# A change to a kernel

A Trainium2 kernel in raw Bass. Each change is traced through the code before it is run; then its result is given, and at the end why.

## The inputs

From the reference program:

~~~python
kernel_name = 'mk_conv_attn_hybrid_d4_conv_nhwc384_r4_16881e'
~~~

The reference program's inputs, by name, type and shape:

~~~text
x: float32 [16, 16, 16, 96]
L0_conv_ln1_w: float32 [96]
L0_conv_ln1_b: float32 [96]
L0_conv_qkv_w: float32 [96, 288]
L0_conv_qkv_b: float32 [288]
L0_conv_proj_w: float32 [96, 96]
L0_conv_proj_b: float32 [96]
L0_conv_rpb_table: float32 [225, 12]
L0_conv_ln2_w: float32 [96]
L0_conv_ln2_b: float32 [96]
L0_conv_mlp_w1: float32 [96, 384]
L0_conv_mlp_b1: float32 [384]
L0_conv_mlp_w2: float32 [384, 96]
L0_conv_mlp_b2: float32 [96]
L1_conv_n1_g: float32 [96]
L1_conv_n1_b: float32 [96]
L1_conv_w_in: float32 [96, 192]
L1_conv_b_in: float32 [192]
L1_conv_k_conv: float32 [3, 3, 1, 192]
L1_conv_on_g: float32 [192]
L1_conv_on_b: float32 [192]
L1_conv_w_out: float32 [192, 96]
L1_conv_b_out: float32 [96]
L1_conv_n2_g: float32 [96]
L1_conv_n2_b: float32 [96]
L1_conv_w1: float32 [96, 384]
L1_conv_b1: float32 [384]
L1_conv_w2: float32 [384, 96]
L1_conv_b2: float32 [96]
L2_attn_Wqkv: float32 [96, 1152]
L2_attn_Wproj: float32 [384, 96]
L2_attn_bproj: float32 [96]
L2_ffn_W1: float32 [384, 96]
L2_ffn_b1: float32 [384]
L2_ffn_W2: float32 [96, 384]
L2_ffn_b2: float32 [96]
L3_attn_Wk: float32 [96, 96]
L3_attn_Wq: float32 [96, 96]
L3_attn_Wv: float32 [96, 96]
L3_attn_Wp: float32 [96, 96]
L3_attn_bp: float32 [96]
L3_ffn_gate_w: float32 [96, 4]
L3_ffn_gate_b: float32 [4]
L3_ffn_w1: float32 [4, 96, 384]
L3_ffn_b1: float32 [4, 384]
L3_ffn_w2: float32 [4, 384, 96]
L3_ffn_b2: float32 [4, 96]
~~~

## The kernel

This version passes the check below. Parts that the changes do not touch are left out, as marked.

~~~python
from contextlib import ExitStack
import numpy as np
import concourse.bass as bass
from concourse import mybir
F32 = mybir.dt.float32
BF16 = mybir.dt.bfloat16
ALU = mybir.AluOpType
ACT = mybir.ActivationFunctionType
AX = mybir.AxisListType
P = 128
IMAGES = 16
SIDE = 16
# ... lines 13 to 34 left out
def after(eng, sem, count):
    if not isinstance(count, int) or count > 0:
        eng.wait_ge(sem, count)
# ... lines 38 to 112 left out
def statistics(dve, k, s, n, count, first=0, unrolled=True):
    alone(dve, k)
    dve.wait_ge(s["x"], n + 1)
    after(dve, s["mv"], n)
    for t in range(count):
        last = dve.bn_stats(k.stats[:, first + t, :], k.X[:, bass.ds(n * count + t, 1), :])
    last.then_inc(s["bn"], 1)
    alone(dve, k)
    dve.wait_ge(s["bn"], n + 1)
    if unrolled:
        for t in range(count):
            last = dve.bn_aggr(k.MV[:, n * count + t, :], k.stats[:, first + t, :])
        last.then_inc(s["mv"], 1)
        return
    for t in range(count):
        last = dve.bn_aggr(k.aggr[:, t, :], k.stats[:, t, :])
    last.then_inc(s["ag"], 1)
    dve.wait_ge(s["ag"], n + 1)
    dve.tensor_copy(tiles_of(k.MV, n * count, count), k.aggr[:, 0:count, :]).then_inc(s["mv"], 1)
def add_and_stats(dve, k, s, n, count, new, replace=False):
    add_new(dve, k, s, n, count, new, replace)
    statistics(dve, k, s, n, count)
# ... lines 135 to 155 left out
    k.hT = [sb(f"hT{i}", [C, 512]) for i in range(2)]
# ... lines 157 to 294 left out
            image_stats(dve, k, s, i)
        dve.wait_ge(s["bvwp"], 1)
        dve.tensor_tensor(k.bp0[:], bank[2][:, 0:C], bp0[:], ALU.add).then_inc(s["bp"], 1)
        yield
    return Stage(gpsimd, tensor, scalar, vector, sync)
def image_stats(dve, k, s, i):
    dve.wait_ge(s[f"x{i // 4}"], 16 * 2 * WS)
    after(dve, s["mv"], i)
    for t in range(2):
        last = dve.bn_stats(k.stats[:, 6 + t, :], k.X[:, 2 * i + t, None, :])
    last.then_inc(s["bn"], 1)
    dve.wait_ge(s["bn"], i + 1)
    for t in range(2):
        last = dve.bn_aggr(k.MV[:, 2 * i + t, :], k.stats[:, 6 + t, :])
    last.then_inc(s["mv"], 1)
def mlp_in_pieces(k, bank, ctx, prefix, w, prev):
    s = k.sems(prefix, LN_SEMS + "T hT up gelu down")
    steps = TILES // 4
    G = k.sb(f"{prefix}_G", [P, KH, 512], F32, ctx)
    def gpsimd(pool):
        for i in range(IMAGES):
            pool.wait_ge(prev["mv"], i + 1)
            t = 4 + 2 * (i % 2)
            normalise(pool, k, s, i, 2, k.Y[i // 2 % 2][:, t:t + 2, :], w["b2"], i // 2 - 1, 2 * i)
            yield
        count, bias = k.next_norm
        pool.wait_ge(s["mv"], 1)
        normalise(pool, k, s, IMAGES, count, k.Y[0][:, 0:count, :], bias, steps, 0)
        yield
    def tensor(pe):
        for m in range(steps):
            pe.wait_ge(s["y"], 2 * m + 2)
            after(pe, s["x"], m)
            for t in range(4):
                last = pe.transpose(bank[0:C, t * P:(t + 1) * P], k.Y[m % 2][:, 4 + t, :], k.ident[:])
            last.then_inc(s["T"], 1)
            yield
            pe.wait_ge(s["hT"], m + 1)
            for j in range(KH):
                if j:
                    pe.wait_ge(s["gelu"], KH * m + j)
                pe.matmul(bank[:], w["w1"][:, j * P:(j + 1) * P], k.hT[m % 2][:], start=True, stop=True).then_inc(s["up"], 1)
                yield
            pe.wait_ge(s["gelu"], KH * (m + 1))
            for t in range(4):
                for j in range(KH):
                    last = pe.matmul(bank[:, t * C:(t + 1) * C], G[:, j, t * P:(t + 1) * P], w["w2"][:, j, :], start=(j == 0), stop=(j == KH - 1))
                if t == 1:
                    yield
            last.then_inc(s["down"], 1)
            yield
    def scalar(act):
        for m in range(steps):
            after(act, s["down"], m)
            for j in range(KH):
                act.wait_ge(s["up"], KH * m + j + 1)
                act.activation(G[:, j, :], bank[:], ACT.Gelu, bias=w["b1"][:, j:j + 1]).then_inc(s["gelu"], 1)
                yield
    def vector(dve):
        for m in range(steps):
            dve.wait_ge(s["T"], m + 1)
            after(dve, s["up"], KH * (m - 1))
            dve.tensor_scalar(k.hT[m % 2][:], bank[0:C, :], w["g"][:], w["b"][:], ALU.mult, ALU.add).then_inc(s["hT"], 1)
            yield
            if m:
                statistics(dve, k, s, m - 1, 4, 2)
                yield
            dve.wait_ge(s["down"], m + 1)
            dve.wait_ge(s["xb"], 2 * m + 2)
            add_new(dve, k, s, m, 4, bank[:, 0:4 * C].rearrange("p (t c) -> p t c", t=4))
            yield
        statistics(dve, k, s, steps - 1, 4, 2)
        yield
    return Stage(gpsimd, tensor, scalar, vector)
def window_attention(k, bank, begin):
    nc = k.nc
    s = k.sems("wa", LN_SEMS + "late init pad bq T hT qk q kx vp v sc add mx sub exp pt pte av rec a oT oTe pj")
    with ExitStack() as ctx:
        def sb(name, shape, dt=F32):
            return k.sb("wa_" + name, shape, dt, ctx)
# ... lines 375 to 382 stand in the diff
        qT = [sb(f"q{i}", [C, TOK]) for i in range(2)]
        kx = [sb(f"kx{i}", [C, G4, TOK]) for i in range(2)]
        vb = [sb(f"vb{i}", [P, 4, H0 // 2, 2 * D0 + 2]) for i in range(4)]
        S = [sb(f"s{i}", [P, H0, WTOK]) for i in range(4)]
        mx = [sb(f"mx{i}", [P, H0, 1]) for i in range(4)]
        PT = [sb(f"pt{i}", [P, 2, 3, P]) for i in range(2)]
        rec = sb("rec", [P, H0 // 2, 2, 1])
        A = [sb(f"a{i}", [P, 2, C]) for i in range(2)]
        AT = sb("at", [C, TOK])
        scale = float(D0) ** -0.5
        with nc.Block() as block:
            @block.sync
            def _(sp):
                begin.sync(sp)
                for dst, src in k.late:
                    sp.dma_start(dst, src, allow_slow_non_contiguous=True).then_inc(s["late"], 16)
                sp.wait_ge(s["late"], 16 * len(k.late))
            @block.gpsimd
            def _(pool):
                run = begin.gpsimd(pool)
                next(run)
                def norm(n):
                    pool.wait_ge(k.sem["set"]["mv"], n + 1)
                    if n == 0:
                        pool.wait_ge(k.sem["set"]["bp"], 1)
                    normalise(pool, k, s, n, 2, k.Y[n % 2][:, 0:2, :], k.bp0, n - 1, 0 if n == 0 else None)
                norm(0)
                pool.tensor_scalar(bqs[:], k.bq0[:], scale, 0.0, ALU.mult, ALU.add).then_inc(s["bq"], 1)
                norm(1)
# ... lines 412 to 421 stand in the diff
                    if u < HALVES:
                        pool.wait_ge(s["mx"], u + 1)
                        x = S[u % 4]
                        pool.tensor_tensor(x[:], x[:], mx[u % 4][:].broadcast_to([P, H0, WTOK]), ALU.subtract).then_inc(s["sub"], 1)
                for _ in behind:
                    pass
            @block.tensor
            def _(pe):
# ... lines 430 to 436 stand in the diff
                def queries_keys(n):
                    pe.wait_ge(s["hT"], n + 1)
                    after(pe, s["v"], n)
                    h = h2[n % 2][:, :, 0, :]
                    pe.matmul(bank[1][0:C, 0:TOK], k.wqkv0[:, 0:C], h, start=True, stop=True)
                    pe.matmul(bank[1][0:C, TOK:2 * TOK], k.wqkv0[:, C:2 * C], h, start=True, stop=True).then_inc(s["qk"], 1)
                def values(n):
                    pe.wait_ge(s["q"], n + 1)
                    for w in range(4):
                        last = pe.matmul(bank[1][:, w * C:(w + 1) * C], h2[n % 2][:, w, :, :].rearrange("p i k -> p (i k)"), k.wqkv0[:, 2 * C:3 * C], start=True, stop=True)
                    last.then_inc(s["vp"], 1)
                def scores(u):
                    n, t = u // 2, u % 2
                    if t == 0:
                        pe.wait_ge(s["q"], n + 1)
                    after(pe, s["add"], u)
                    if u < BEHIND:
                        keep_warm(pe, k, bank[3][:])
                    for w in range(2):
                        o = (2 * t + w) * WTOK
                        for g in range(3):
                            rows = slice(32 * g, 32 * g + 32)
                            last = pe.matmul(bank[3 + g][w * WTOK:(w + 1) * WTOK, 0:G4 * WTOK], qT[n % 2][rows, o:o + WTOK],
                                             kx[n % 2][rows, :, o:o + WTOK], start=True, stop=True)
                    last.then_inc(s["sc"], 1)
                def probs_t(u, b):
                    pe.wait_ge(s["exp"], u + 1)
                    after(pe, s["pte"], 2 * u + b)
                    for j in range(3):
                        h = 2 * (3 * b + j)
                        last = pe.transpose(bank[2][:, j * P:(j + 1) * P],
                                            S[u % 4][:, h:h + 2, :].rearrange("p h k -> p (h k)"), k.ident[:])
                    last.then_inc(s["pt"], 1)
# ... lines 470 to 476 stand in the diff
                    for j in range(H0 // 2):
                        for w in range(2):
                            last = pe.matmul(bank[7][w * WTOK:(w + 1) * WTOK, j * 18:(j + 1) * 18],
                                             PT[u % 2][:, j // 3, j % 3, w * WTOK:(w + 1) * WTOK], vb[n % 4][:, 2 * t + w, j, :],
                                             start=True, stop=True)
# ... lines 482 to 488 stand in the diff
                def project(n):
                    pe.wait_ge(s["oTe"], n + 1)
                    for t in range(2):
                        last = pe.matmul(bank[0][:, t * C:(t + 1) * C], AT[:, t * P:(t + 1) * P], k.wp0[:], start=True, stop=True)
                    last.then_inc(s["pj"], 1)
                begin.tensor(pe)
                keep_warm(pe, k, bank[3][:], 16)
                pe.wait_ge(s["pad"], 1)
                pe.wait_ge(k.sem["set"]["pad"], 1)
                behind = later.tensor(pe)
                for u in range(FIRST, LAST + 1):
                    n, odd = u // 2, u % 2 == 1
                    r = (u - BEHIND) % 4 if u >= BEHIND else None
                    if u == BEHIND:
# ... lines 503 to 528 stand in the diff
            def _(act):
                def pt_out(u, b):
                    act.wait_ge(s["pt"], 2 * u + b + 1)
                    if b == 0:
                        after(act, s["av"], u - 1)
                    act.activation(PT[u % 2][:, b, :, :], bank[2][:, 0:384].rearrange("p (j q) -> p j q", j=3), ACT.Copy).then_inc(s["pte"], 1)
                def exps(u):
                    act.wait_ge(s["sub"], u + 1)
                    act.activation(S[u % 4][:], S[u % 4][:], ACT.Exp).then_inc(s["exp"], 1)
                def out_t(n):
                    act.wait_ge(s["oT"], n + 1)
                    after(act, s["pj"], n)
                    act.activation(AT[:], bank[0][0:C, 0:TOK], ACT.Copy).then_inc(s["oTe"], 1)
                def tokens(n):
                    act.wait_ge(s["T"], n + 1)
                    after(act, s["vp"], n - 1)
                    act.activation(h2[n % 2][0:C], bank[0][0:C, 0:TOK].rearrange("p (v k) -> p v k", v=4)[:, :, None, :].broadcast_to([C, 4, 2, WTOK]),
                                   ACT.Identity, bias=k.b1[:], scale=k.g1[:]).then_inc(s["hT"], 1)
                def queries(n):
                    act.wait_ge(s["kx"], n + 1)
                    after(act, s["sc"], 2 * n - 2)
                    act.activation(qT[n % 2][:], bank[1][0:C, 0:TOK], ACT.Identity, bias=bqs[:], scale=scale).then_inc(s["q"], 1)
                def values(n):
                    act.wait_ge(s["vp"], n + 1)
                    after(act, s["av"], 2 * n - 6)
                    for half in range(2):
                        rows = slice(half * WTOK, (half + 1) * WTOK)
                        src = bank[1][rows, 0:4 * C].rearrange("p (v j i d) -> p v j i d", v=4, i=2, d=D0)
                        last = act.activation(vb[n % 4][rows, :, :, half * D0:(half + 1) * D0], src[:, :, :, half, :], ACT.Copy)
                    last.then_inc(s["v"], 1)
                begin.scalar(act)
                act.wait_ge(s["bq"], 1)
                act.wait_ge(s["pad"], 1)
                behind = later.scalar(act)
                for u in range(FIRST, LAST + 1):
                    n, odd = u // 2, u % 2 == 1
                    r = (u - BEHIND) % 4 if u >= BEHIND else None
                    if u == BEHIND:
# ... lines 567 to 584 stand in the diff
                        queries(n + 1)
                    if not odd and n + 2 < IMAGES:
# ... lines 587 to 592 stand in the diff
                    n, t = u // 2, u % 2
                    dve.wait_ge(s["av"], u + 1)
                    if t == 0:
                        after(dve, s["oT"], n - 1)
                    o = bank[7][:, 0:108].rearrange("p (j c) -> p j c", c=18)
                    dve.reciprocal(rec[:], o[:, :, 16:18, None]).then_inc(s["rec"], 1)
                    dve.wait_ge(s["rec"], u + 1)
                    dve.tensor_tensor(A[n % 2][:, t, :].rearrange("p (j i d) -> p j i d", j=H0 // 2, i=2),
                                      o[:, :, 0:16].rearrange("p j (i d) -> p j i d", i=2),
                                      rec[:].broadcast_to([P, H0 // 2, 2, D0]), ALU.mult).then_inc(s["a"], 1)
                def residual(n):
                    dve.wait_ge(s["pj"], n + 1)
                    dve.wait_ge(s["xb"], n + 1)
                    add_new(dve, k, s, n, 2, bank[0][:, 0:2 * C].rearrange("p (t c) -> p t c", t=2))
                def keys_by_head(n):
                    dve.wait_ge(s["qk"], n + 1)
                    after(dve, s["sc"], 2 * n - 2)
                    dve.scalar_tensor_tensor(out=kx[n % 2][:], in0=bank[1][0:C, None, TOK:2 * TOK].broadcast_to([C, G4, TOK]),
                                             scalar=k.bk0[:], in1=k.headmask[:, :, None].broadcast_to([C, G4, TOK]),
                                             op0=ALU.add, op1=ALU.mult).then_inc(s["kx"], 1)
                def biased_scores(u):
                    x = S[u % 4]
                    dve.wait_ge(s["sc"], u + 1)
                    if u == 0:
                        dve.wait_ge(k.sem["set"]["bias"], 1)
                    after(dve, s["pt"], 2 * u - 6)
                    dve.tensor_tensor(x[:].rearrange("p (g j) k -> p g (j k)", g=3), k.banks[:, 3:6, 0:G4 * WTOK],
                                      k.bias0[:].rearrange("p (g j) k -> p g (j k)", g=3), ALU.add).then_inc(s["add"], 1)
                    dve.wait_ge(s["add"], u + 1)
                    dve.tensor_reduce(mx[u % 4][:, :, 0], x[:], AX.X, ALU.max).then_inc(s["mx"], 1)
                run = begin.vector(dve)
                next(run)
                for t in vb:
                    last = dve.memset(t[:], 0.0)
                last.then_inc(s["init"], 1)
                dve.wait_ge(s["init"], 1)
                for t in vb:
                    dve.memset(t[0:WTOK, :, :, 2 * D0:2 * D0 + 1], 1.0)
                    dve.memset(t[WTOK:P, :, :, 2 * D0 + 1:2 * D0 + 2], 1.0)
                for t in h2:
                    last = dve.memset(t[C:P], 0.0)
                last.then_inc(s["pad"], 1)
                next(run)
                behind = later.vector(dve)
                for u in range(FIRST, LAST + 1):
                    n, odd = u // 2, u % 2 == 1
# ... lines 639 to 656 stand in the diff
                    pass
def mlp(k, bank, prefix, w):
    nc = k.nc
    s = k.sems(prefix, LN_SEMS + "T hT up gelu down")
    steps = TILES // 4
    with ExitStack() as ctx:
        G = [k.sb(f"{prefix}_G{i}", [P, KH, 512], F32, ctx) for i in range(2)]
        with nc.Block() as block:
            @block.gpsimd
            def _(pool):
                k.clear_retired()
                def body(n, slot, first):
                    normalise(pool, k, s, n, 4, k.Y[slot][:, 0:4, :], w["b2"], n - 1)
                pairs(pool, steps, body)
                next_first_step(pool, k, s, steps)
            @block.tensor
            def _(pe):
                def down(n, slot):
                    pe.wait_ge(s["gelu"], KH * (n + 1))
                    after(pe, s["x"], n)
                    for t in range(4):
                        for j in range(KH):
                            last = pe.matmul(bank[7][:, t * C:(t + 1) * C], G[slot][:, j, t * P:(t + 1) * P], w["w2"][:, j, :],
                                             start=(j == 0), stop=(j == KH - 1))
                    last.then_inc(s["down"], 1)
                def body(n, slot, first):
                    pe.wait_ge(s["y"], n + 1)
                    after(pe, s["hT"], n)
                    for t in range(4):
                        last = pe.transpose(bank[6][0:C, t * P:(t + 1) * P], k.Y[slot][:, t, :], k.ident[:])
                    last.then_inc(s["T"], 1)
                    if not first:
                        down(n - 1, 1 - slot)
                    pe.wait_ge(s["hT"], n + 1)
                    after(pe, s["gelu"], KH * (n - 1))
                    for j in range(KH):
                        pe.matmul(bank[3 * slot + j][:], w["w1"][:, j * P:(j + 1) * P], k.hT[slot][:], start=True, stop=True).then_inc(s["up"], 1)
                pairs(pe, steps, body)
                down(steps - 1, 1)
            @block.scalar
            def _(act):
                def body(n, slot, first):
                    after(act, s["down"], n - 1)
                    for j in range(KH):
                        act.wait_ge(s["up"], KH * n + j + 1)
                        act.activation(G[slot][:, j, :], bank[3 * slot + j][:], ACT.Gelu, bias=w["b1"][:, j:j + 1]).then_inc(s["gelu"], 1)
                pairs(act, steps, body)
            @block.vector
            def _(dve):
                def residual(n):
                    dve.wait_ge(s["down"], n + 1)
                    dve.wait_ge(s["xb"], n + 1)
                    add_new(dve, k, s, n, 4, bank[7][:, 0:4 * C].rearrange("p (t c) -> p t c", t=4))
                    statistics(dve, k, s, n, 4, unrolled=False)
                def body(n, slot, first):
                    dve.wait_ge(s["T"], n + 1)
                    after(dve, s["up"], KH * (n - 1))
                    dve.tensor_scalar(k.hT[slot][:], bank[6][0:C, :], w["g"][:], w["b"][:], ALU.mult, ALU.add).then_inc(s["hT"], 1)
                    if not first:
                        residual(n - 1)
                pairs(dve, steps, body)
                residual(steps - 1)
def raster(t, y):
    return t.rearrange("p (y i v c) -> p y v i c", y=2, i=WS, v=2)[:, y]
def conv_mixer(k, bank):
    nc = k.nc
    s = k.sems("cm", LN_SEMS + "z T hT in p taps acc1 conv ct loc mix bn2 ag2 va2 rs2 z2 zT zTe out diag init")
    with ExitStack() as ctx:
        def sb(name, shape, dt=F32):
            return k.sb("cm_" + name, shape, dt, ctx)
        NARROW = CI - P
        part = (P, NARROW)
        grid = [sb(f"g{i}", [P, 2, GRID, GRID]) for i in range(2)]
        acc = [sb(f"acc{i}", [P, TOK]) for i in range(2)]
        acc1 = sb("accb", [P, TOK])
        diag = sb("diag", [P, 6, NARROW])
        loc = sb("loc", [P, 2, CI])
        st2, ag2 = sb("st2", [P, 2, 6]), sb("ag2", [P, 2, 2])
        v2, r2 = sb("v2", [P, 2, 1]), sb("r2", [P, 2, 1])
        Z = sb("z", [P, 2, CI])
        ZT = sb("zT", [P, 2, 2, P])
        with nc.Block() as block:
# ... lines 739 to 895 left out
            def _(dve):
# ... lines 897 to 913 left out
                def residual(n):
                    dve.wait_ge(s["out"], n + 1)
                    dve.wait_ge(s["xb"], n + 1)
                    add_and_stats(dve, k, s, n, 2, bank[6][:, 0:2 * C].rearrange("p (t c) -> p t c", t=2), replace=True)
                def body(n, slot, first, last):
# ... lines 919 to 921 left out
                    for tap in range(9):
                        if tap == 5 and n >= 2:
                            residual(n - 2)
# ... lines 925 to 937 left out
                residual(IMAGES - 2)
                norm2(IMAGES - 1)
                norm2b(IMAGES - 1)
                residual(IMAGES - 1)
# ... lines 942 to 952 left out
def full_attention(k, bank):
    nc = k.nc
    s = k.sems("fa", LN_SEMS + "sum total mean centre less sign init pad T hT pj e sc nm zt aug st exp av otr rec nrm ote out")
    with ExitStack() as ctx:
# ... lines 957 to 972 left out
        with nc.Block() as block:
# ... lines 974 to 989 left out
            def _(pe):
# ... lines 991 to 1040 left out
                def project(m, j, b):
                    if j == 0:
                        pe.wait_ge(s["hT"], m + 1)
                    if j < 4:
                        for i in range(2):
                            w = (k.wq2 if j < 2 else k.wk2)[:, 2 * (j % 2) + i, :, :].rearrange("c h d -> c (h d)")
                            last = pe.matmul(bank[b][:, i * TOK:(i + 1) * TOK], w, k.hT[m % 2][:, 0:TOK], start=True, stop=True)
                    else:
                        last = pe.matmul(bank[b][:, 0:H2 * D2], k.hT[m % 2][:, (j - 4) * P:(j - 3) * P], k.wv2[:], start=True, stop=True)
                    last.then_inc(s["pj"], 1)
                def work(v):
                    n, p = v // PAIRS2, v % PAIRS2
                    m, fetch = n + 1, n + 1 < IMAGES
                    if p == 0:
                        if fetch:
                            tokens(m)
                        if n < IMAGES:
                            pe.wait_ge(s["e"], 6 * n + 4)
                            project(n, 5, 7)
                    elif p == 1:
                        if fetch:
                            pe.wait_ge(s["e"], 6 * m)
                            project(m, 0, 7)
                        if n >= 1:
                            out(n - 1)
                    elif p == 2 and fetch:
                        pe.wait_ge(s["e"], 6 * m + 1)
                        project(m, 1, 7)
                        after(pe, s["x"], n)
                        project(m, 2, 6)
                    elif p == 3 and fetch:
                        pe.wait_ge(s["e"], 6 * m + 2)
                        project(m, 3, 7)
                        pe.wait_ge(s["e"], 6 * m + 3)
                        project(m, 4, 6)
                tokens(0)
                for j in range(5):
                    project(0, j, (7, 0, 1, 2, 6)[j])
# ... lines 1079 to 1089 left out
            def _(act):
                def exps(v):
                    b = 2 * (v % 2)
                    act.wait_ge(s["st"], v + 1)
                    after(act, s["av"], v - 1)
                    act.activation(E[v % 2][:], k.banks[:, b:b + 2, :].rearrange("p i (c q) -> p i c q", c=2), ACT.Exp).then_inc(s["exp"], 1)
# ... lines 1096 to 1099 left out
                def project(m, j, b):
                    act.wait_ge(s["pj"], 6 * m + j + 1)
                    pair = slice(2 * (j % 2), 2 * (j % 2) + 2)
                    if j == 0:
                        after(act, s["st"], PAIRS2 * (m - 1))
                    if j < 2:
                        act.activation(A[m % 2][:, pair, :], bank[b][:].rearrange("p (a b) -> p a b", a=2), ACT.Copy, scale=scale).then_inc(s["e"], 1)
                    elif j < 4:
                        act.activation(B[m % 2][:, pair, :], bank[b][:].rearrange("p (a b) -> p a b", a=2), ACT.Identity, bias=k.ones2[:]).then_inc(s["e"], 1)
                    else:
                        if j == 4:
                            after(act, s["av"], PAIRS2 * (m - 1))
                        act.activation(V[m % 2][:, j - 4, :, :].rearrange("p h (i d) -> p (h i) d", i=2)[:, :, 0:HALF],
                                       bank[b][:, 0:H2 * D2].rearrange("p (h d) -> p h d", d=HALF), ACT.Copy).then_inc(s["e"], 1)
                act.wait_ge(s["init"], 2)
                tokens(0)
                for j in range(5):
                    project(0, j, (7, 0, 1, 2, 6)[j])
                for v in range(UNITS + 1):
                    n, p = v // PAIRS2, v % PAIRS2
                    m, fetch = n + 1, n + 1 < IMAGES
                    if v >= 1:
                        exps(v - 1)
                    if p == 0:
                        if fetch:
                            tokens(m)
                        if n < IMAGES:
                            project(n, 5, 7)
                    elif p == 1 and fetch:
                        project(m, 0, 7)
                    elif p == 2 and fetch:
                        project(m, 1, 7)
                        project(m, 2, 6)
                    elif p == 3 and fetch:
                        project(m, 3, 7)
                        project(m, 4, 6)
            @block.vector
            def _(dve):
# ... lines 1138 to 1163 left out
                def residual(n):
                    dve.wait_ge(s["out"], n + 1)
                    dve.wait_ge(s["xb"], n + 1)
                    add_new(dve, k, s, n, 2, bank[6][:, 0:2 * C].rearrange("p (t c) -> p t c", t=2))
# ... lines 1168 to 1179 left out
                for v in range(UNITS + 2):
# ... lines 1181 to 1190 left out
                    if p == 1 and n >= 1:
                        residual(n - 1)
                    if p == 2 and n >= 1:
                        statistics(dve, k, s, n - 1, 2)
                    if UNITS - 5 <= v < UNITS:
                        signs(v - UNITS + 5)
                statistics(dve, k, s, IMAGES - 1, 2)
def binary_ffn(k, bank, ctx, nxt):
# ... lines 1199 to 1203 left out
    hT = sb("hT", [C, GT * P])
# ... lines 1205 to 1307 left out
    def vector(dve):
# ... lines 1309 to 1335 left out
        def quantised_output(g):
# ... lines 1337 to 1345 left out
            statistics(dve, k, s, g, GT)
# ... lines 1347 to 1360 left out
def causal_attention(k, bank, ctx, nxt):
# ... lines 1362 to 1404 left out
    def tensor(pe):
# ... lines 1406 to 1472 left out
        def project(m, q, b, i):
            if q == 0 and i == 0:
                pe.wait_ge(s["hT"], 2 * m + 2)
            g = 2 * (q % 3) + i
            w = k.wqv3 if q < 3 else k.wk3
            for j in range(NJ):
                last = pe.matmul(bank[b][strip(j), i * TOK:(i + 1) * TOK], w[:, g, :], k.hT[j // 2][:, j % 2 * TOK:(j % 2 + 1) * TOK],
                                 start=True, stop=True)
            if i == 1:
                last.then_inc(s["ab"], 1)
# ... lines 1483 to 1498 left out
        def out_t(n, half):
            pe.wait_ge(s["oc"], NJ * (n + 1))
            for jj in range(2):
                for t in range(2):
                    last = pe.transpose(bank[6 + half][:, (2 * jj + t) * C:(2 * jj + t + 1) * C], OC[:, 2 * half + jj, t * P:(t + 1) * P], k.ident[0:C, 0:C])
            last.then_inc(s["bt"], 1)
        def work(u, i):
# ... lines 1506 to 1509 left out
            elif slot == 1 and fetch:
                if m == 1 and i == 0:
                    pe.wait_ge(prev["ar2"], GROUPS)
                project(m, 0, 7, i)
            elif slot == 2 and fetch:
                project(m, 1, 5, i)
            elif slot == 3 and fetch:
                project(m, 2, 6, i)
            elif slot == 4 and fetch:
                if i == 0:
                    pe.wait_ge(s["abe"], 6 * m + 1)
                project(m, 3, 7, i)
# ... lines 1522 to 1525 left out
            elif slot == 6 and fetch:
# ... lines 1527 to 1529 left out
                project(m, 4, 5, i)
            elif slot == 7 and write:
                out_t(n - 1, i)
            elif slot == 8 and fetch:
                if i == 0:
                    pe.wait_ge(s["abe"], 6 * m + 5)
                project(m, 5, 5, i)
# ... lines 1537 to 1552 left out
        for q in range(6):
            for i in range(2):
                project(0, q, (2, 3, 4, 5, 0, 1)[q], i)
# ... lines 1556 to 1580 left out
        for i in range(2):
            out_t(NG - 1, i)
        for _ in run:
            pass
    def scalar(act):
        def exps(u):
            act.wait_ge(s["st"], u + 1)
            after(act, s["av"], u // 2 - 1)
            p = u % 2
            act.activation(E[u // 2 % 2][:, 2 * p:2 * p + 2, :], k.banks[:, 2 * p:2 * p + 2, 0:3 * P], ACT.Exp).then_inc(s["exp"], 1)
# ... lines 1591 to 1594 left out
        def project(m, q, b):
            act.wait_ge(s["ab"], 6 * m + q + 1)
            if q in (0, 3):
                after(act, s["st"], UN * (m - 1))
            g = 2 * (q % 3)
            dst = (A if q < 3 else B)[m % 2][:].rearrange("p (t g) -> p g t", g=H3)[:, g:g + 2, :]
            src = bank[b][:].rearrange("p (g t) -> p g t", g=2)
            if q < 3:
                act.activation(dst, src, ACT.Copy, scale=k.rows3[:, 0:1]).then_inc(s["abe"], 1)
            else:
                act.activation(dst, src, ACT.Identity, bias=k.rows3[:, 1:2]).then_inc(s["abe"], 1)
# ... lines 1606 to 1616 left out
        def work(u):
# ... lines 1618 to 1622 left out
            elif slot in (1, 2, 3, 4) and fetch:
                project(m, slot - 1, (7, 5, 6, 7)[slot - 1])
            elif slot == 5 and write:
                out(n - 1)
            elif slot in (6, 8) and fetch:
                project(m, 1 + slot // 2, 5)
# ... lines 1629 to 1633 left out
        for q in range(3):
            project(0, q, (2, 3, 4)[q])
        yield
        for q in range(3, 6):
            project(0, q, (5, 0, 1)[q - 3])
# ... lines 1639 to 1641 left out
        for u in range(UNITS + 2):
            if u >= 2:
                exps(u - 2)
# ... lines 1645 to 1651 left out
    def vector(dve):
# ... lines 1653 to 1667 left out
        def heads_out(step):
            n, h = step // H3, step % H3
            dve.wait_ge(s["av"], step + 1)
            after(dve, s["nrm"], step)
            dve.transpose(T1[:], bank[4][:, 0:TOK]).then_inc(s["otr"], 1)
            dve.wait_ge(s["otr"], step + 1)
            dve.reciprocal(rc[:], blocks1[:, :, 0:1]).then_inc(s["rec"], 1)
            dve.wait_ge(s["rec"], step + 1)
            after(dve, s["ote"], step)
            dve.tensor_tensor(blocks2[:, :, D3:2 * D3], blocks1[:, :, D3:2 * D3],
                              rc[:].broadcast_to([P, TOK // 32, D3]), ALU.mult).then_inc(s["nrm"], 1)
            dve.wait_ge(s["nrm"], step + 1)
            if h == 0:
                after(dve, s["pj"], n - 1)
            dve.transpose(OT[n % 2][:, h * TOK:(h + 1) * TOK], T2[:]).then_inc(s["ote"], 1)
        def residual(n, half):
            dve.wait_ge(s["bt"], 2 * n + half + 1)
            dve.wait_ge(s["xb"], n + 1)
            add_new(dve, k, s, 2 * n + half, 4, bank[6 + half][:, 0:4 * C].rearrange("p (t c) -> p t c", t=4))
# ... lines 1687 to 1692 left out
        for u in range(1, UNITS + 3):
# ... lines 1694 to 1698 left out
            if slot in (8, 9) and n >= 1:
                statistics(dve, k, s, 2 * (n - 1) + slot - 8, 4)
# ... lines 1701 to 1704 left out
            if u % 2 == 0 and u >= 4:
                heads_out(u // 2 - 2)
            if slot == 7 and n >= 1:
                residual(n - 1, 0)
                residual(n - 1, 1)
        for half in range(2):
            residual(NG - 1, half)
        for half in range(2):
            statistics(dve, k, s, 2 * (NG - 1) + half, 4)
# ... lines 1714 to 1716 left out
def experts(k, bank, ctx, out):
# ... lines 1718 to 1816 left out
    def scalar(act):
# ... lines 1818 to 1822 left out
        def exps(n, slot):
            act.wait_ge(s["gate"], GATE * n + 3)
            act.activation(L[slot][:], L[slot][:], ACT.Exp).then_inc(s["exp"], 1)
# ... lines 1826 to 1833 left out
        exps(0, 0)
# ... lines 1835 to 1837 left out
        for n, slot, first, last in order:
            for e in range(EXPERTS):
# ... lines 1840 to 1843 left out
                if e == 2 + first and not last:
                    exps(n + 1, 1 - slot)
# ... lines 1846 to 1924 left out
        k.banks = ctx.enter_context(nc.psum_tensor("bank", [P, 8, 512], F32))
        bank = [k.banks[:, i, :] for i in range(8)]
# ... lines 1927 to 1991 left out
~~~

## The check

Each version is built for the chip and then run in the instruction-level simulator with its race detector on. The run must end, and the outputs must be finite and agree with the reference within bounds. A version can fail by a data race, a semaphore race, a deadlock, NaN or inf, wrong values, a read of memory that it has not written, or a refusal by the build. The simulator fills memory that was never written with NaN and refuses most reads of bytes that still belong to an earlier tile.

## Change 1, to the kernel above

~~~diff
--- before.py
+++ after.py
@@ -375,8 +375,8 @@
         G4 = H0 // 3
         HALVES = 2 * IMAGES
         STEPS = TILES // 4
-        FIRST, LAST = -4, HALVES + 10
-        BEHIND = 11
+        FIRST, LAST = -4, HALVES + 12
+        BEHIND = 13
         later = mlp_in_pieces(k, bank[6], ctx, "ml0", k.mlp0, s)
         bqs = sb("bqs", [C, 1])
         h2 = [sb(f"h2{i}", [P, 4, 2, WTOK]) for i in range(2)]
@@ -412,10 +412,10 @@
                 next(run)
                 norm(2)
                 behind = later.gpsimd(pool)
-                for u in range(HALVES + 7):
-                    if u == 8:
+                for u in range(HALVES + 9):
+                    if u == 10:
                         pool.wait_ge(s["late"], 16 * len(k.late))
-                    if u % 2 == 0 and u >= 8:
+                    if u % 2 == 0 and u >= 10:
                         next(behind)
                     if u % 2 == 1 and u // 2 + 3 < IMAGES:
                         norm(u // 2 + 3)
@@ -430,7 +430,7 @@
                 def tokens_t(n):
                     pe.wait_ge(s["y"], n + 1)
                     after(pe, s["hT"], n)
-                    after(pe, s["x"], n - 4)
+                    after(pe, s["x"], n - 5)
                     for t in range(2):
                         last = pe.transpose(bank[0][0:C, t * P:(t + 1) * P], k.Y[n % 2][:, t, :], k.ident[:])
                     last.then_inc(s["T"], 1)
@@ -470,7 +470,7 @@
                 def attend(u):
                     n, t = u // 2, u % 2
                     after(pe, s["a"], u)
-                    if u < BEHIND - 3:
+                    if u < BEHIND - 4:
                         keep_warm(pe, k, bank[7][:])
                     pe.wait_ge(s["pte"], 2 * u + 2)
                     pe.wait_ge(s["v"], n + 1)
@@ -482,7 +482,8 @@
                     last.then_inc(s["av"], 1)
                 def outputs_t(n):
                     pe.wait_ge(s["a"], 2 * n + 2)
-                    pe.wait_ge(s["hT"], min(n + 5, IMAGES))
+                    pe.wait_ge(s["hT"], min(n + 6, IMAGES))
+                    after(pe, s["x"], n)
                     for t in range(2):
                         last = pe.transpose(bank[0][0:C, t * P:(t + 1) * P], A[n % 2][:, t, :], k.ident[:])
                     last.then_inc(s["oT"], 1)
@@ -503,26 +504,26 @@
                         pe.wait_ge(s["late"], 16 * len(k.late))
                     if 0 <= u < HALVES:
                         scores(u)
-                    if 0 <= u - 2 < HALVES:
-                        probs_t(u - 2, 0)
+                    if 0 <= u - 3 < HALVES:
+                        probs_t(u - 3, 0)
                     if r is not None:
                         next(behind)
-                    if 0 <= u - 2 < HALVES:
-                        probs_t(u - 2, 1)
-                    if odd and 0 <= n - 2 < IMAGES:
-                        outputs_t(n - 2)
+                    if 0 <= u - 3 < HALVES:
+                        probs_t(u - 3, 1)
+                    if odd and 0 <= n - 3 < IMAGES:
+                        outputs_t(n - 3)
                     if odd and n + 2 < IMAGES:
                         queries_keys(n + 2)
-                    if 0 <= u - 3 < HALVES:
-                        attend(u - 3)
+                    if 0 <= u - 4 < HALVES:
+                        attend(u - 4)
                     if r == 1:
                         next(behind)
                     if not odd and n + 2 < IMAGES:
                         tokens_t(n + 2)
                     if r == 1:
                         next(behind)
-                    if odd and 0 <= n - 2 < IMAGES:
-                        project(n - 2)
+                    if odd and 0 <= n - 3 < IMAGES:
+                        project(n - 3)
                     elif not odd and 0 <= n + 1 < IMAGES:
                         values(n + 1)
             @block.scalar
@@ -567,18 +568,16 @@
                         act.wait_ge(s["late"], 16 * len(k.late))
                     if odd and 0 <= n + 1 < IMAGES:
                         values(n + 1)
-                    if 0 <= u - 1 < HALVES and r != 2:
-                        exps(u - 1)
-                    if 0 <= u - 2 < HALVES:
-                        pt_out(u - 2, 0)
-                    if 0 <= u - 1 < HALVES and r == 2:
+                    if 0 <= u - 3 < HALVES:
+                        pt_out(u - 3, 0)
+                    if 0 <= u - 1 < HALVES and r != 1:
                         exps(u - 1)
                     if r == 1:
                         next(behind)
-                    if 0 <= u - 2 < HALVES:
-                        pt_out(u - 2, 1)
-                    if odd and 0 <= n - 2 < IMAGES:
-                        out_t(n - 2)
+                    if 0 <= u - 3 < HALVES:
+                        pt_out(u - 3, 1)
+                    if odd and 0 <= n - 3 < IMAGES:
+                        out_t(n - 3)
                     if r == 1:
                         next(behind)
                     if not odd and 0 <= n + 1 < IMAGES:
@@ -587,6 +586,8 @@
                         tokens(n + 2)
                     if r == 1:
                         next(behind)
+                    if 0 <= u - 1 < HALVES and r == 1:
+                        exps(u - 1)
             @block.vector
             def _(dve):
                 def heads_out(u):
@@ -639,18 +640,18 @@
                     r = (u - BEHIND) % 4 if u >= BEHIND else None
                     if u == BEHIND:
                         dve.wait_ge(s["late"], 16 * len(k.late))
-                    if 0 <= u - 4 < HALVES:
-                        heads_out(u - 4)
+                    if 0 <= u - 5 < HALVES:
+                        heads_out(u - 5)
                     if 0 <= u < HALVES:
                         biased_scores(u)
-                    if not odd and 0 <= n - 3 < IMAGES:
-                        residual(n - 3)
+                    if not odd and 0 <= n - 4 < IMAGES:
+                        residual(n - 4)
                     if not odd and 0 <= n + 1 < IMAGES:
                         keys_by_head(n + 1)
                     if r == 0 or r == 3 or (r == 1 and u > BEHIND + 1):
                         next(behind)
-                    if odd and 0 <= n - 3 < IMAGES:
-                        statistics(dve, k, s, n - 3, 2)
+                    if odd and 0 <= n - 4 < IMAGES:
+                        statistics(dve, k, s, n - 4, 2)
                     if odd and 3 <= n + 4 < IMAGES:
                         image_stats(dve, k, k.sem["set"], n + 4)
                 for _ in behind:
~~~

### Trace

1. The diff, hunk by hunk.
 - Constants: `LAST` 42 to 44, `BEHIND` 11 to 13 (HALVES = 32).
 - Pool: loop to u = 40; the `late` wait and first `next(behind)` at u = 10.
 - `tokens_t`: `x` wait n-4 becomes n-5 (bank 0).
 - `attend`: `keep_warm` into bank 7 for u < 9.
 - `outputs_t`: `hT` wait min(n+6, 16), plus a new wait `x` >= n (bank 0).
 - PE loop: `probs_t` lag 3, `outputs_t` and `project` at n-3, `attend` lag 4.
 - ACT loop: `pt_out` lag 3, now before `exps(u - 1)`; `out_t` at n-3; `exps` goes to the end of the trip when r == 1.
 - DVE loop: `heads_out` lag 5, `residual` and `statistics` at n-4.

2. Does the S ring of four still hold? `biased_scores(u)` writes `S[u % 4]` after `pt` >= 2u-6, which is both transposes of unit u-4. With the new lag, `probs_t(u-4, 1)` is in PE trip u-1, before `scores(u)`. At u = 4: `pt` >= 2, given in PE trip 3. That trip needs `exp` >= 1 (ACT trip 1) and, for b = 1, `pt_out(0, 0)` in ACT trip 3. Nothing there needs DVE trip 4. `mx[u % 4]` is covered too: `pt` of u-4 implies exp, which implies sub of u-4. Ring and liveness both hold, with no spare slot.

3. PT has two slots. `pt_out(u, 0)` waits `av` >= u-1, so `attend(u-2)` is complete. That is PE trip u+2 against ACT trip u+3. `attend(u)` in PE trip u+4 waits `pte` >= 2u+2, given in ACT trip u+3. Bank 2: `probs_t(u, b)` waits `pte` >= 2u+b, so the preceding copy is complete. Within a trip, PE's `probs_t(u-3, 1)` needs only `pt_out(u-3, 0)`, which ACT now issues before `exps`. Ordered.

4. vb has four slots: `values(m)` on ACT waits `av` >= 2m-6, image m-4 complete. With m = n+1 at ACT trip 2n+1, the last needed unit is 2n-5, attended in PE trip 2n-1. No later PE work is demanded, so neither overwrite nor cycle.

5. Bank 7, rec and A. `attend(u)` waits `a` >= u, from `heads_out(u-1)` at the head of DVE trip u+4, the same trip number as the attend. It needs `av` >= u from PE trip u+3 only. A has two slots: `heads_out(2n)` at DVE trip 2n+5 waits `oT` >= n-1, which is `outputs_t(n-2)` in PE trip 2n+3. `outputs_t(n)` in PE trip 2n+7 waits `a` >= 2n+2, given in DVE trip 2n+6. The single `rec` is rewritten only after `av` >= u+1, and `attend(u)` had waited for `a` >= u, so the earlier reader is complete.

6. Bank 0 is the tight one; writers are `tokens_t`, `outputs_t`, `project`. PE order around image n: `project(n-1)` in trip 2n+5, `tokens_t(n+5)` in 2n+6, `outputs_t(n)` and `project(n)` in 2n+7.
 - `tokens_t(m)` follows `project(m-6)`; DVE's `residual(m-6)` gives `x` = m-5. The wait is exactly m-5. First case: m = 6, trip 8, `x` >= 1; for m = 5 no project has happened.
 - `outputs_t(n)` follows `tokens_t(n+5)`, read by ACT `tokens`, `hT` = n+6. n = 0: trip 7 after `tokens_t(5)`, `hT` >= 6. n = 10: trip 27 after `tokens_t(15)`, `hT` >= 16. Exact.

7. What about the tail, where no `tokens_t` carries the `x` wait? n = 11: PE trip 29 writes bank 0 after `project(10)` in trip 27. `a` >= 24 comes from `heads_out(23)`, at the head of DVE trip 28, and `residual(10)` comes later in that same trip. So `a` alone would leave the residual's read of bank 0 unordered. The added `after(pe, s["x"], n)` demands x >= 11, which is `residual(10)`. For n = 15: trip 37 against `residual(14)` in DVE trip 36. Closed by the added line.

8. Can those `x` waits lock? `tokens_t(n+5)` in PE trip 2n+6 needs `residual(n-1)` in DVE trip 2n+6. Before it DVE does `heads_out(2n+1)` (attend in PE trip 2n+5) and `biased_scores(2n+6)` (scores at the head of PE trip 2n+6, `pt` from trip 2n+5). `residual` needs `pj` >= n, PE trip 2n+5. `keys_by_head` and `next(behind)` come after the residual. No cycle. AT: `out_t(n)` waits `pj` >= n, and `project(n)` waits `oTe` >= n+1; ACT and PE both run them in trip 2n+7.

9. The r == 1 trip, u = 14. PE: `probs_t(11, 0)`, up0, `probs_t(11, 1)`, `attend(10)`, up1, `tokens_t(9)`, up2, `values(8)`. ACT: `pt_out(11, 0)`, gelu0, `pt_out(11, 1)`, gelu1, `queries(8)`, `tokens(9)`, gelu2, `exps(13)`. up1 waits gelu0, up2 waits gelu1: both come earlier on ACT. `queries(8)` needs `keys_by_head(8)` in DVE trip 14, free of ACT's trip. `values(8)` on PE needs `q` from `queries(8)`, which ACT issues in the same trip after gelu1 and which needs no later PE work. The late `exps(13)` is first needed by `probs_t(13, 0)` in PE trip 16. The conditions `r != 1` and `r == 1` partition the trips, None included, so each unit's exp occurs once. Some `next(behind)` context on ACT lies in left-out lines, but the three calls match KH = 3 gelus.

10. Generator counts. Steps are 8 and r = 0 falls on 13, 17, ..., 41; r = 3 on 16, ..., 44 = `LAST`. PE: 4 + 2 calls per group, 48, against 6 yields a step, 48. ACT: 24 of 24. DVE: 8 + 8 + 7 = 23, then the drain does the last statistics. Pool: u = 10, 12, ..., 40 is 16 calls for 16 images, and the drain does the next norm.

11. Cross-stage liveness. Pool call i at u = 10+2i waits `prev["mv"]` >= i+1, from `statistics(i)` in DVE trip 2i+9. Pool has already issued sub 2i+9. That DVE trip needs `av` for unit 2i+4 (PE trip 2i+8) and `scores(2i+9)`; neither needs sub 2i+10. PE's step T(m) in trip 13+4m waits `y` >= 2m+2, pool u = 12+4m; `ml0` `x` >= m comes from DVE trip 12+4m, whose `down` is PE trip 12+4m. m = 0: T(0) at 13, images 0 and 1 normalised at 10 and 12.

12. `late`: pool waits for it at u = 10, before its first use of `w["b2"]`; the other engines wait at u == BEHIND, before their first `next(behind)`. `keep_warm` in `attend` follows the `a` >= u wait, so bank 7 has been read. The last `keep_warm` there is for u = 8, in trip 12. No new operand, buffer or shape appears.

13. Weighing. No wait is one short, no cycle appears and the counts end exactly. The riskiest access is `outputs_t(n)` writing bank 0 in the tail while `residual(n-1)` may still read it, closed by `after(pe, s["x"], n)`. The bodies of `normalise`, `add_new` and `alone` are left out; the printed lines give no reason to doubt them under the longer lag. The forecast is that the version passes.

Verdict before the run: it passes the check (chance of passing: 89 in 100).

### Result

The version passed the check. It also gave the right result on a Trainium2 chip.

## Why change 1 passed

A near version failed with a data race:

~~~text
PsumBankConflict: PSUM bank conflict (core 0): PE WRITE(bank) and the earlier DVE READ(bank) both use PSUM bank 0, partitions 0-31, and nothing orders them: the earlier instruction is DVE instruction #299 and engine PE is only synchronized with DVE instructions through #297.
Prior Instruction I-3426 : DVE TensorTensor wait:S[wa_xb]>=12 out=[dt.float32@X_set+2112:[[3072, 128], [1, 192]]] in=[dt.float32@X_set+2112:[[3072, 128], [1, 192]], dt.float32@bank_set:[[4096, 128], [1, 192]]] op=AluOpType.add  update:S[wa_x]++1
[cut]
~~~

From that version to this one:

~~~diff
--- before.py
+++ after.py
@@ -484,4 +484,5 @@
                     pe.wait_ge(s["a"], 2 * n + 2)
                     pe.wait_ge(s["hT"], min(n + 6, IMAGES))
+                    after(pe, s["x"], n)
                     for t in range(2):
                         last = pe.transpose(bank[0][0:C, t * P:(t + 1) * P], A[n % 2][:, t, :], k.ident[:])
~~~

The weakest place is bank 0 once `tokens_t` has run out of images. `residual` now runs at n-4, `outputs_t` at n-3. Until image 10, `tokens_t(n+5)`, one PE trip before `outputs_t(n)`, waits `x` >= n. Later, for the even images 12 and 14, only the added `after(pe, s["x"], n)` states that order.

The message gives `wait:S[wa_xb]>=12` and `update:S[wa_x]++1`, so the DVE read is `residual(11)`. The PE writer is not named; it is likely `outputs_t(12)`. That runs in PE trip 31. Its `a` >= 26 comes from `heads_out(25)` at the head of DVE trip 30, and `scores(31)` waits `add` >= 31, also before `residual(11)` in that trip. This fits DVE #299 with PE synchronized only through #297.

For n = 11, PE trip 29 first runs the MLP transpose, whose `x` >= 4 follows `residual(10)` in DVE trip 28. That likely explains why the report starts one image later. With the added line, `outputs_t(12)` waits `x` >= 12, the increment of `residual(11)`.

The rule comes from the message and the PSUM page: two engines touching one bank and quadrant need an order. The page says the chip raises `PSUM_COLLISION` rather than arbitrating.

The trace in hindsight. The forecast was right. Step 7 decided it: in the tail `a` stops short of the residual, and the added `x` wait covers it. Recounting the trips, ring depths and the 48, 24, 23 and 16 generator calls agrees with the code. One remark is false: step 9 says that some `next(behind)` context on ACT lies in left-out lines, but the listing and the diff together print the whole ACT loop, with its three calls. Step 7's examples, n = 11 and n = 15, are also ordered by the MLP transpose's own `x` wait in PE trips 29 and 37; the exposed images are the even ones, 12 and 14. The message names the read of `residual(11)`, which points to n = 12; it says nothing of 14. Step 13 leaned on the hidden bodies of `normalise`, `add_new` and `alone`. The pass settles that doubt for the simulator, and the correct chip result agrees.

To carry over. When a consumer is moved a pipeline stage later, check each reused PSUM bank in the drain trips, where the instruction that carried the reader's wait is no longer issued, and work through both even and odd images.
